# A change to a kernel

A Trainium2 kernel in Tile. Each change is traced through the code before it is run; then its result is given, and at the end why.

## The inputs

From the reference program:

~~~python
kernel_name = 'mk_xattn_ffn_d2_seqx_r8_ca89b7'
~~~

The reference program's inputs, by name, type and shape:

~~~text
x: float32 [64, 128, 128]
fside_BxSxS_0: float32 [64, 128, 128]
ctx_1024: float32 [64, 120, 128]
L0_xattn_Wq: float32 [128, 128]
L0_xattn_bq: float32 [128]
L0_xattn_Wk: float32 [128, 128]
L0_xattn_bk: float32 [128]
L0_xattn_Wv: float32 [128, 128]
L0_xattn_bv: float32 [128]
L0_xattn_Wp: float32 [128, 128]
L0_xattn_bp: float32 [128]
L0_ffn_wqkv: float32 [24, 128]
L0_ffn_w1: float32 [8, 704, 128]
L0_ffn_w2: float32 [8, 128, 352]
L1_xattn_W_q: float32 [128, 128]
L1_xattn_b_q: float32 [128]
L1_xattn_W_k: float32 [128, 128]
L1_xattn_b_k: float32 [128]
L1_xattn_W_v: float32 [128, 128]
L1_xattn_b_v: float32 [128]
L1_xattn_W_o: float32 [128, 128]
L1_xattn_b_o: float32 [128]
L1_ffn_Wg: float32 [8, 128]
L1_ffn_bg: float32 [8]
L1_ffn_W1: float32 [8, 64, 128]
L1_ffn_W2: float32 [8, 128, 64]
~~~

## The kernel

This version passes the check below. Parts that the changes do not touch are left out, as marked.

~~~python
from contextlib import ExitStack
import concourse.bass as bass
import concourse.tile as tile
from concourse import mybir
from concourse.masks import make_identity
from concourse._compat import with_exitstack
F32 = mybir.dt.float32
I32 = mybir.dt.int32
AF = mybir.ActivationFunctionType
ALU = mybir.AluOpType
AX = mybir.AxisListType
PSUM = bass.MemoryType.PSUM
ET = mybir.EngineType
ORDERED = {ET.PE, ET.Activation, ET.DVE, ET.Pool}
B = 64
GB = 4
NG = B // GB
S = 128
D = 128
# ... lines 20 to 23 left out
KF = 128
KC = 120
E = 8
ROW = D + E
F = 352
NF = 3
TT = 256
CAP = B * S + TT
NTL = (2 * B * S + E * (TT - 1)) // TT
GA = 10
NA = (2 * GA * GB * S - E * (TT - 1)) // TT
R = 64
# ... lines 36 to 39 left out
def transformer_kernel(ctx, tc, a, out):
    nc = tc.nc
    const = ctx.enter_context(tc.tile_pool(name="const", bufs=1))
    resid = ctx.enter_context(tc.tile_pool(name="resid", bufs=1))
    xg = []
# ... lines 45 to 52 left out
    begin.enter_context(tc.manual_schedule(engines=ORDERED | {ET.SP}))
# ... lines 54 to 58 left out
    def load_const(name, shape, src):
        t = const.tile(shape, F32, name=f"c_{name}", tag=f"c_{name}")
        nc.sync.dma_start(t, src)
        return t
# ... lines 63 to 74 left out
    rows = ctx.enter_context(tc.tile_pool(name="rows", bufs=2))
    class Norm:
# ... lines 77 to 81 left out
        def stats(self, b):
            if self.n < 2:
                if b % GB == 0:
                    self.halves[b // GB] = stat.tile(
                        [S, GB, 6], F32, name=f"st{self.n}", tag=f"st{self.n}", bufs=3
                    )
                nc.vector.bn_stats(self.halves[b // GB][:, b % GB, :], xg[b // GB][:, b % GB, :])
                return
            st = stat.tile([S, 6], F32, name="st", tag="st")
            nc.vector.bn_stats(st, xg[b // GB][:, b % GB, :])
            nc.vector.bn_aggr(self.mv[:, b, :], st)
# ... lines 93 to 120 left out
        def roots(self, b0, b1):
            if self.n < 2:
                for g in range(b0 // GB, b1 // GB):
                    self.put_together(g)
                return
            r = self.rstd[:, b0:b1]
            nc.gpsimd.tensor_scalar(r, self.mv[:, b0:b1, 1], EPS, 1.0, ALU.add, ALU.mult)
            nc.gpsimd.tensor_tensor(r, r, power.to_broadcast([S, b1 - b0]), ALU.pow)
            nc.gpsimd.tensor_scalar(
                self.mv[:, b0:b1, 0], self.mv[:, b0:b1, 0], -1.0, 1.0, ALU.mult, ALU.mult
            )
        def normed(self, g, pool=rows, bufs=2, width=D, xn=None, js=range(GB)):
            if xn is None:
                xn = pool.tile([S, GB, width], F32, name="xn", tag="xn", bufs=bufs)
            for j in js:
                b = g * GB + j
                nc.gpsimd.tensor_scalar(
                    xn[:, j, :D], xg[g][:, j, :], self.mv[:, b, 0:1], self.rstd[:, b : b + 1],
                    ALU.add, ALU.mult,
                )
            return xn
# ... lines 142 to 145 left out
    norms = [Norm(n) for n in range(4)]
# ... lines 147 to 161 left out
    def keys_of(w, src, g, n0, pk):
        nc.tensor.matmul(
            pk[:, : GB * n0], lhsT=w["wk"], rhs=src.rearrange("d b k -> d (b k)"),
            start=True, stop=True,
        )
        for v in range(NV):
            nc.scalar.activation(
                K2[g % 2][:, v, :, 0:n0], pk[:, : GB * n0].rearrange("p (b k) -> p b k", b=GB),
                AF.Identity, bias=w["bk"][:, v : v + 1], scale=kmask[:, v : v + 1],
            )
# ... lines 172 to 185 left out
    def attention(layer, w, norm, first, aside):
# ... lines 187 to 190 left out
        with ExitStack() as es:
            work = es.enter_context(tc.tile_pool(name=f"work{layer}", bufs=2))
# ... lines 193 to 200 left out
            src, q4s, xnTs, ps_, pavs, pts, ots, normed = {}, {}, {}, {}, {}, {}, {}, {}
            def loads(g):
                n = KF if first else KC
                t = work.tile([D, GB, n], F32, name="kvT", tag="kvT")
# ... lines 205 to 220 left out
            def mtile():
                return banks.tile([128, 512], F32, name="bank", tag="bank")
# ... lines 223 to 338 left out
            def round_(ba, bc, rnd):
                one, two = ((0, 2), (1, 3)) if rnd % 2 == 0 else ((1, 3), (0, 2))
# ... lines 341 to 358 left out
            def values(b, v):
# ... lines 360 to 364 left out
                for i in range(2):
                    for c, (_, n) in enumerate(chunks):
# ... lines 367 to 373 left out
            def out1(b):
                ov = rows.tile([128, NV * S], F32, name="ov", tag="ov")
                nc.scalar.copy(ov, pavs.pop(b)[:, : NV * S])
                ots[b] = ov
            def out2(b):
                ov = ots.pop(b)
# ... lines 380 to 387 left out
                nc.vector.tensor_tensor(
                    o, pt[:, :, 0:HD], rs.unsqueeze(2).to_broadcast([S, H, HD]), ALU.mult
                )
                pts[b] = o
            def out3(b):
                pt = mtile()
                nc.tensor.transpose(pt[:, :S], pts.pop(b).rearrange("q h d -> q (h d)"), ident)
# ... lines 395 to 397 left out
            def out4(b):
                po = mtile()
                nc.tensor.matmul(po[:, :D], lhsT=oTs.pop(b), rhs=w["wo"], start=True, stop=True)
                pos_[b] = po
            def out5(b):
                xr = xg[b // GB][:, b % GB, :]
                nc.vector.tensor_tensor(xr, xr, pos_.pop(b)[:, :D], ALU.add)
                aside.made(b)
            def norm_of(g):
                if g < NG:
                    normed[g] = norm.normed(g)
                    biased(g)
            def biased(g):
                nc.gpsimd.tensor_tensor(
                    xg[g], xg[g], w["bo"].unsqueeze(1).to_broadcast([S, GB, D]), ALU.add
                )
            if first:
# ... lines 415 to 428 left out
            for it in range(B + 5):
                def on(back, *steps):
                    b = it - back
                    if 0 <= b < B:
                        for f in steps:
                            f(b)
                def rounds(*which):
                    ba = it if it < B else None
                    bc = it - 2 if 0 <= it - 2 < B else None
# ... lines 438 to 440 left out
                if first and it % GB == 2:
                    norm_of(it // GB + 2)
                if 2 <= it <= B + 1:
                    ps_[it - 2] = work.tile([128, nc_, 4, 512], F32, name="p", tag="p")
# ... lines 445 to 448 left out
                if first:
# ... lines 450 to 464 left out
                    aside.end(it, work, mtile)
                else:
                    on(3, *vals)
                    rounds(0, 1)
                    aside.piece(mtile)
                    if it < GB - 1:
                        prep_batch(it + 1)
                    prep(it, 0)
                    on(4, out3)
                    on(3, out2)
                    on(5, out4)
                    aside.call(it, mtile)
                    prep(it, 1)
# ... lines 478 to 488 stand in the diff
                    aside.fetch_for(it)
                    aside.call(it, mtile)
                ps_.pop(it - 3, None)
                yield
            aside.rest(mtile)
    QM = 2 * GB
    order = const.tile([128, E], F32, name="order")
    for e in range(E):
        nc.vector.memset(order[:, e : e + 1], float(E - e))
    class Router:
        def __init__(self, pool, layer, norm, nlog, wr, logits, chosen, xnT_of, parts, when=(8, 9)):
# ... lines 500 to 502 left out
            self.logits, self.chosen, self.xnT_of, self.parts = logits, chosen, xnT_of, parts
            self.lg, self.rows, self.mtile, self.t = {}, {}, None, -1
            self.done, self.last, self.probe = 0, [], None
            self.gens = [self.back(), self.front(), self.sent()]
            self.due = [0, 0, 0]
        def call(self, probe, mtile):
            self.mtile, self.probe = mtile, probe
            self.t += 1
            for k, gen in enumerate(self.gens):
                if self.due[k] <= self.t:
                    self.due[k] = next(gen, 1 << 30)
        def rest(self, mtile):
            self.mtile = mtile
            self.t = 1 << 20
            while min(self.due) < 1 << 30:
                self.call(None, mtile)
        def sent(self):
            while self.last or min(self.due[:2]) < 1 << 30:
                if self.last:
                    self.last.pop(0)(self.probe)
                yield self.t + (2 if self.t < 2 * B else 1)
        def front(self):
            for q, gs in enumerate(self.parts):
                for u, g in enumerate(gs):
                    made_at, at = self.when
                    yield 2 * (GB * g + made_at)
                    self.norm.roots(GB * g, GB * g + GB)
                    made = self.norm.normed(g, self.rp, 6, ROW)
                    yield 2 * (GB * g + at)
                    xnT = self.xnT_of(g)
                    self.norm.turned(made, self.mtile(), xnT)
                    yield 2 * (GB * g + at) + 1
# ... lines 535 to 539 left out
                    self.rows[q].append(made)
# ... lines 541 to 551 left out
        def back(self):
            for q, gs in enumerate(self.parts):
                while self.done <= q:
                    yield 0
                n = len(gs) * GB
                lg = self.lg.pop(q)[:, :n, :]
                l = []
                yield from self.logits(self, lg, n, l)
                yield from self.best(l[0], n, l)
                yield from self.chosen(self, gs[0] * GB, n, self.rows.pop(q), *l[1:])
        def tl(self, name, n, w=E):
            return self.rp.tile([S, QM, w], F32, name=name, tag=name)[:, :n, :]
        def best(self, lg, n, l):
            tl = self.tl
            def wide(x):
                return x.to_broadcast([S, n, E])
            order_b = order.unsqueeze(1).to_broadcast([S, n, E])
            def first_at(l, m, name):
                eq = tl("eq", n)
                nc.vector.tensor_tensor(eq, l, wide(m), ALU.is_equal)
                nc.vector.tensor_tensor(eq, eq, order_b, ALU.mult)
                at = tl("at", n, 1)
                nc.vector.tensor_reduce(at, eq, AX.X, ALU.max)
                one = tl(name, n)
                nc.vector.tensor_tensor(one, order_b, wide(at), ALU.is_equal)
                return one
            m1, m2 = tl("m1", n, 1), tl("m2", n, 1)
            nc.vector.tensor_reduce(m1, lg, AX.X, ALU.max)
# ... lines 580 to 583 left out
            nc.vector.tensor_scalar(cap, one1, -BIG, BIG / 2.0, ALU.mult, ALU.add)
            rest = tl("rest", n)
            nc.vector.tensor_tensor(rest, lg, cap, ALU.min)
            nc.vector.tensor_reduce(m2, rest, AX.X, ALU.max)
# ... lines 588 to 591 left out
            nc.vector.tensor_tensor(e2, m2, m1, ALU.subtract)
# ... lines 593 to 595 left out
        def shares(self, e2, n, of=1.0):
            s1, s2 = self.tl("s1", n, 1), self.tl("s2", n, 1)
            nc.vector.tensor_scalar(s1, e2, 1.0 / of, 1.0 / of, ALU.mult, ALU.add)
            nc.vector.reciprocal(s1, s1)
            nc.vector.tensor_tensor(s2, e2, s1, ALU.mult)
            return s1, s2
    def logits0(rt, mix, n, l):
        shape = [S, n, E, E]
        q = mix[:, :, 0:E].unsqueeze(3).to_broadcast(shape)
        k = mix[:, :, E : 2 * E].unsqueeze(2).to_broadcast(shape)
        v = mix[:, :, 2 * E : 3 * E].unsqueeze(2).to_broadcast(shape)
        p = rt.rp.tile([S, QM, E, E], F32, name="pp", tag="pp")[:, :n]
        r1, r2 = rt.tl("r1", n), rt.tl("r2", n)
        nc.gpsimd.tensor_tensor(p, q, k, ALU.mult)
        yield 0
        nc.vector.tensor_reduce(r1, p, AX.X, ALU.max)
        nc.gpsimd.tensor_tensor(p, p, r1.unsqueeze(3).to_broadcast(shape), ALU.subtract)
# ... lines 613 to 615 left out
        nc.vector.tensor_reduce(r1, p, AX.X, ALU.add)
        nc.gpsimd.tensor_tensor(p, p, v, ALU.mult)
        yield 0
        nc.vector.tensor_reduce(r2, p, AX.X, ALU.add)
        yield 0
        nc.vector.reciprocal(r1, r1)
        nc.vector.tensor_tensor(r2, r2, r1, ALU.mult)
        l.append(r2)
    def logits1(rt, lg, n, l):
        nc.vector.tensor_tensor(lg, lg, bg.unsqueeze(1).to_broadcast([S, n, E]), ALU.add)
        l.append(lg)
        yield 0
    hbm = ctx.enter_context(tc.tile_pool(name="hbm", bufs=1, space=bass.MemoryType.DRAM))
    xs = hbm.tile([E * CAP, ROW], F32, name="xs", tag="xs")
    ys = hbm.tile([NTL * TT, D], F32, name="ys", tag="ys")
    place = ctx.enter_context(tc.tile_pool(name="place", bufs=1))
    at = place.tile([S, B, 2], I32, name="at", tag="at")
    posns = place.tile([S, 2, B], F32, name="posns", tag="posns")
    chosen = place.tile([S, 2, B, E], F32, name="chosen", tag="chosen")
    spacer = place.tile([1, 1], F32, name="spacer", tag="spacer")
    zero = place.tile([S, 2, ROW], F32, name="zero", tag="zero")
    nc.vector.memset(zero, 0.0)
# ... lines 638 to 641 left out
    def behind(ins, earlier):
        for e in earlier:
            tc.add_manual_dep(ins.ins, e.ins.name, AFTER, reason="rows of one array")
    def scatter(probe, j, k, xn):
# ... lines 646 to 649 left out
        s = nc.gpsimd.indirect_dma_start(
            xs, bass.IndirectOffsetOnAxis(at[:, j, k : k + 1], 0), xn, None
        )
        if scatters:
            tc.declare_no_dep(s.ins, group="scatters", reason="rows of their own")
        behind(s, [scatters[-DEEP] if len(scatters) >= DEEP else spare[0]])
        tc.add_to_no_dep_group("scatters", s.ins)
        scatters.append(s)
    def dispatch(rt, q0, n, made, one1, one2, e2):
        m = rt.tl("m", n)
        nc.vector.tensor_tensor(m, one1, one2, ALU.add)
        two = [rt.tl(f"share{k}", n) for k in range(2)]
        for k, (one, share) in enumerate(zip((one1, one2), rt.shares(e2, n))):
            nc.gpsimd.tensor_copy(chosen[:, k, q0 : q0 + n, :], one)
            nc.gpsimd.tensor_tensor(two[k], one, share.to_broadcast([S, n, E]), ALU.mult)
        for u, xn in enumerate(made):
            part = slice(u * GB, u * GB + GB)
            nc.gpsimd.tensor_tensor(xn[:, :, D:], two[0][:, part, :], two[1][:, part, :], ALU.add)
        yield 0
        pm = rt.mtile()[:, : 2 * n * E].rearrange("p (u q e) -> p u q e", u=2, e=E)
        for u, w in enumerate((upper, ones)):
# ... lines 671 to 681 left out
        nc.vector.tensor_tensor_scan(
            sums[:, 1:], flat, zero[:, 0, : E * n], 0.0, ALU.add, ALU.add
# ... lines 684 to 687 left out
        nc.vector.tensor_tensor(start, filled[-1] if filled else first_row, low[:, :, 0], ALU.subtract)
        after = place.tile([S, E], F32, name=f"filled_{q0}", tag=f"filled_{q0}")
        nc.vector.tensor_tensor(after, start, high[:, :, n - 1], ALU.add)
        filled.append(after)
        yield 0
        row = rt.rp.tile([S, E, QM], F32, name="row", tag="row")[:, :, :n]
        nc.vector.tensor_tensor(row, low, counts[:, 0], ALU.add)
        nc.vector.tensor_tensor(row, row, start.unsqueeze(2).to_broadcast([S, E, n]), ALU.add)
        yield 0
        for k, one in enumerate((one1, one2)):
            nc.vector.tensor_tensor(one, one, row.rearrange("p e q -> p q e"), ALU.mult)
            pos = posns[:, k, q0 : q0 + n]
            nc.vector.tensor_reduce(pos, one, AX.X, ALU.add)
            nc.vector.tensor_copy(at[:, q0 : q0 + n, k], pos)
        for j in range(n):
            rt.last.append(lambda probe, j=j: [scatter(probe, q0 + j, k, made[j // GB][:, j % GB, :]) for k in range(2)])
    lists_ = ctx.enter_context(tc.tile_pool(name="lists", bufs=1))
    back = place.tile([S, B, 2], I32, name="back", tag="back")
# ... lines 706 to 711 stand in the diff
            skip_runtime_bounds_check_because="it is clamped where it is made",
        )
    def tiles_before(top, name, more):
        shape = [S, E, CAP // TT]
        count, nt = small(f"count_{name}", [S, E]), small(f"nt_{name}", [S, E])
        nc.vector.tensor_tensor(count, top, first_row, ALU.subtract)
        if not more:
            nc.vector.tensor_scalar(count, count, float(TT - 1), None, ALU.subtract)
        used = small("used", shape)
        nc.vector.tensor_tensor(
            used, count.unsqueeze(2).to_broadcast(shape), steps256.unsqueeze(1).to_broadcast(shape),
            ALU.is_gt,
        )
        nc.vector.tensor_reduce(nt, used, AX.X, ALU.add)
        return nt
    def summed(nt, name):
        begin = small(f"begin_{name}", [S, 1 + E])
        nc.vector.memset(begin[:, 0:1], 0.0)
        nc.vector.tensor_tensor_scan(begin[:, 1:], nt, zero[:, 0, :E], 0.0, ALU.add, ALU.add)
        return begin
    def tile_list(name, n, begin, off):
        shape = [1, n, E]
        ge = small(f"ge_{name}", shape)
        te, tr = small(f"te_{name}", [1, n]), small(f"tr_{name}", [1, n])
        none = small(f"none_{name}", [1, n])
        t = tiles[:, :n]
        nc.vector.tensor_tensor(
            ge, t.unsqueeze(2).to_broadcast(shape),
            begin[0:1, :E].unsqueeze(1).to_broadcast(shape), ALU.is_ge,
        )
        nc.vector.tensor_reduce(te, ge, AX.X, ALU.add)
        yield
        nc.vector.tensor_scalar(te, te, 1.0, None, ALU.subtract)
        nc.vector.tensor_tensor(ge, ge, off[0:1, :].unsqueeze(1).to_broadcast(shape), ALU.mult)
        yield
        nc.vector.tensor_reduce(tr, ge, AX.X, ALU.max)
        nc.vector.tensor_tensor(none, t, begin[0:1, E:].to_broadcast([1, n]), ALU.is_ge)
        nc.vector.tensor_scalar(none, none, float(E * CAP), None, ALU.mult)
        yield
        nc.vector.scalar_tensor_tensor(tr, t, float(TT), tr, ALU.mult, ALU.add)
        nc.vector.tensor_tensor(tr, tr, none, ALU.add)
        nc.vector.tensor_scalar(tr, tr, float(E * CAP - TT), None, ALU.min)
        yield
        te_i, tr_i = small(f"te_i_{name}", [1, n], I32), small(f"tr_i_{name}", [1, n], I32)
        nc.vector.tensor_copy(te_i, te)
# ... lines 757 to 762 stand in the diff
        nt = tiles_before(filled[GA // 2 - 1], "a", False)
        yield
        begin_a = summed(nt, "a")
        off = small("off_a", [S, E])
        nc.vector.scalar_tensor_tensor(off, begin_a[:, :E], -float(TT), first_row, ALU.mult, ALU.add)
        yield
        yield from tile_list("a", NA, begin_a, off)
        while len(filled) < NG // 2:
            yield
        top = filled[-1]
        nt = tiles_before(top, "b", True)
        yield
# ... lines 775 to 817 stand in the diff
                s = work.tile([128, GB, NS, S], F32, name="q4", tag="q4", bufs=3)
                return s.rearrange("p b s q -> p (b s q)")
# ... lines 820 to 829 stand in the diff
            x, y = (s[:, n + TT * k : n + TT * (k + 1)].rearrange("p (h d) -> p h d", h=2) for k in range(2))
            xT_of[t] = s[:, n + 2 * TT : n + 3 * TT]
            share = s[:, n + 3 * TT : n + 3 * TT + 2].rearrange("p (h d) -> p h d", h=2)
            first_ = scatters[2 * GA * GB - DEEP : 2 * GA * GB]
            assert len(first_) == DEEP
            for dst, src in ((x, xs[bass.ds(r, TT), :D]), (share, xs[bass.ds(r, TT), bass.ds(e + D, 1)])):
                f = nc.sync.dma_start(dst, src.rearrange("(h p) d -> p h d", p=S))
                if t < NA:
                    tc.declare_no_dep(f.ins, group="scatters", reason="rows of the first groups")
                    behind(f, first_)
                    tc.add_to_no_dep_group("scatters", f.ins)
                if dst is x:
                    nc.sync.dma_start(
                        w.rearrange("p c f -> p (c f)"),
                        a["w12"][bass.ds(e, 1)].rearrange("e p f -> p (e f)"),
                    )
            w_of[t], x_of[t], share_of[t], y_of[t] = w, x, share, y
        def zeros(e):
            r = value(TILES["top"][:, e : e + 1], E * CAP - TT)
            z = nc.sync.dma_start(xs[bass.ds(r, TT)].rearrange("(h p) d -> p h d", p=S), zero)
            tc.declare_no_dep(z.ins, group="scatters", reason="rows of no token")
            tc.add_to_no_dep_group("scatters", z.ins)
        def turn(t):
            x = x_of.pop(t)
            pt = mtile()[:, :TT]
# ... lines 855 to 857 left out
        def hidden(t):
            w, xT = w_of[t], xT_of.pop(t)
            p = work.tile([128, 2, 4, 512], F32, name="p", tag="p").rearrange("p c a n -> p (c a n)")
            hT = p[:, : NF * TT].rearrange("p (c t) -> p c t", c=NF)
            for c in range(NF):
# ... lines 863 to 867 left out
                sa = p[:, (NF + c) * TT : (NF + c + 1) * TT]
                nc.scalar.activation(sa, ph[:, 0, :], AF.Silu)
                nc.vector.tensor_tensor(hT[:, c, :], sa, ph[:, 1, :], ALU.mult)
            hT_of[t] = hT
        def project(t):
            w, hT = w_of.pop(t), hT_of.pop(t)
            po = mtile()[:, : 2 * D].rearrange("p (h d) -> p h d", h=2)
            for h in range(2):
                for c in range(NF):
                    nc.tensor.matmul(
                        po[:, h, :], lhsT=hT[:, c, h * S : (h + 1) * S], rhs=w[:, c, 256:],
                        start=(c == 0), stop=(c == NF - 1),
                    )
# ... lines 881 to 888 stand in the diff
                for _ in range(2):
# ... lines 890 to 905 stand in the diff
            yield
        yield
        fetch(2)
        turn(0)
        for t in range(NTL):
            if t + 1 < NTL:
                turn(t + 1)
            hidden(t)
            if t:
                project(t - 1)
# ... lines 916 to 923 stand in the diff
            yield
        project(NTL - 1)
    class Ahead:
        def ahead(self, it):
            for b in range(*((4, 8), (8, 12), (12, 13), (13, 14))[it] if it < 4 else (it + 10, it + 11)):
                if b < B:
                    self.lead(b)
    class Aside0(Ahead):
        def __init__(self):
            parts = [(2 * k, 2 * k + 1) for k in range(NG // 2)]
            self.steps, self.probe = lists(), None
            self.router = Router(rp, 0, norms[1], 3 * E, wr0, logits0, dispatch, self.xnT_of, parts)
        def xnT_of(self, g):
            return self.router.rp.tile([D, GB * S], F32, name="xnT", tag="xnT", bufs=1)
        def lead(self, b):
            norms[0].stats(b)
            if b % GB == GB - 1:
                norms[0].roots(b + 1 - GB, b + 1)
        def begin(self):
            self.xn = rows.tile([S, GB, D], F32, name="xn", tag="xn", bufs=2)
            norms[0].alone(0, 1, self.xn)
            norms[0].alone(1, GB, self.xn)
        def normed(self, j):
            return self.xn
        def made(self, b):
            norms[1].stats(b)
        def call(self, it, mtile):
# ... lines 951 to 956 stand in the diff
                next(self.tiles)
        def rest(self, mtile):
            for _ in self.tiles:
                pass
    rp = ctx.enter_context(tc.tile_pool(name="route", bufs=1))
    wr0 = const.tile([D, 3 * E], F32, name="c_wqkvT", tag="c_wqkvT")
    aside0 = Aside0()
    steps = attention(0, l0, norms[0], True, aside0)
    next(steps)
    l0.update(attention_weights("a0_", ("wq", "bq")))
    hmask = load_const("hmask", [128, NS], a["hmask"])
    next(steps)
    l0.update(attention_weights("a0_", ("wv", "bv")))
    smask = load_const("smask", [128, NV], a["smask"])
    load_x(1)
    next(steps)
    l0.update(attention_weights("a0_", ("wo", "bo")))
# ... lines 974 to 976 left out
    upper = load_const("upper", [128, 128], a["upper"])
    ones = load_const("ones", [128, 128], a["ones"])
    first_row = load_row("first_row", E)
    spare.append(
        nc.sync.dma_start(xs[E * CAP - TT :].rearrange("(h p) d -> p h d", p=S), zero)
    )
    aside0.begin()
    zeros_and_ones(VS[1][0])
    next(steps)
    begin.close()
    for g in range(4, NG):
        load_x(g)
    l1 = attention_weights("a1_")
# ... lines 990 to 997 stand in the diff
        for _ in range(B - 2):
            next(steps)
    with tc.manual_schedule(engines=ORDERED | {ET.SP}):
        for _ in steps:
# ... lines 1002 to 1008 stand in the diff
                nc.gpsimd.memset(t, 0.0)
                self.gates.append(t)
            parts = [(2 * k, 2 * k + 1) for k in range(GA // 2)] + [(g,) for g in range(GA, NG)]
            self.router = Router(
                rp, 1, norms[3], E, wr1, logits1, self.weigh, self.xnT_of, parts, (8.5, 9.5)
            )
            self.work = self.experts()
        def fetch(self, n):
            for b in range(self.b, min(self.b + n, B)):
                if b % 2 == 0:
                    self.got[b // 2] = self.pool.tile([S, 2, 2, D], F32, name="yb", tag="yb", bufs=5)
                y = self.got[b // 2]
                for k in range(2):
                    nc.gpsimd.indirect_dma_start(
                        y[:, k, b % 2, :], None, ys,
                        bass.IndirectOffsetOnAxis(back[:, b, k : k + 1], 0),
                    )
            self.b = min(self.b + n, B)
        def lead(self, b):
            if b % 2 == 0:
                j, y = b % GB, self.got.pop(b // 2)
                x = xg[b // GB][:, j : j + 2, :]
# ... lines 1031 to 1052 stand in the diff
        def weigh(self, rt, q0, n, made, one1, one2, e2):
            t = self.gates[0]
            self.gates.reverse()
            for one, s in zip((one1, one2), rt.shares(e2, n, 2.0)):
                nc.vector.tensor_tensor(one, one, s.to_broadcast([S, n, E]), ALU.mult)
            nc.vector.tensor_tensor(t[:, :n, :E], one1, one2, ALU.add)
            for u in range(n // GB):
                self.ready.append((q0 // GB + u, t[:, u * GB : u * GB + GB, :]))
            yield 0
        def experts(self):
            for g in range(NG):
                while not self.ready:
                    yield
                of, gates = self.ready.pop(0)
# ... lines 1067 to 1071 left out
                xnT = self.xnTs.pop(g)
# ... lines 1073 to 1080 left out
                pg = [self.mtile().rearrange("p (c t) -> p c t", c=4) for _ in range(GB)]
                for c in range(4):
                    for j in range(GB):
                        r = slice(32 * j, 32 * j + 32)
# ... lines 1085 to 1087 left out
                for j in range(GB):
                    h = hT[:, :, j * S : (j + 1) * S]
                    nc.vector.tensor_tensor(h, h, pg[j], ALU.mult)
                yield
                for j0 in range(0, GB, 2):
# ... lines 1093 to 1099 left out
                    x = xg[g][:, j0 : j0 + 2, :]
                    nc.vector.tensor_tensor(x, x, po, ALU.add)
                    if j0:
                        nc.sync.dma_start(
                            out[g * GB : (g + 1) * GB].rearrange("b p d -> p b d"), xg[g]
                        )
                    yield
        def call(self, it, mtile):
            self.router.call(None, mtile)
        def piece(self, mtile):
            self.mtile = mtile
            next(self.work, None)
        def rest(self, mtile):
            self.mtile = mtile
            while next(self.work, self) is not self:
                for _ in range(3):
# ... lines 1116 to 1125 stand in the diff
def _laid_out(inp):
    import numpy as np
    A = {k: np.asarray(v) for k, v in inp.items()}
    def moved(w):
        w = w.reshape(-1, NV, 4, 2 * HD)[:, ::-1]
        return w.transpose(0, 2, 1, 3).reshape(-1, D)
    heads = np.arange(D).reshape(4, NV, 2, HD)
    hm, km, sm = (np.zeros((D, n), np.float32) for n in (NS, NV, NV))
    for v in range(NV):
        km[heads[:, 1 - v].ravel(), v] = 1.0
        sm[np.arange(4) * 32 + 16 * v, v] = 1.0
# ... lines 1137 to 1142 left out
    k = moved(c.reshape(B * KC, D)).reshape(B, KC, 1, D)
    o["ctx_k"] = np.where(km.T > 0, k, sm.T).transpose(3, 2, 0, 1)
    v = np.zeros((B, KC, H // 2, 2, 32), np.float32)
    for i in range(2):
        v[:, :, :, i, 16 * i : 16 * i + HD] = c.reshape(B, KC, H // 2, 2, HD)[:, :, :, i]
        v[:, :, :, i, 16 * i + HD] = 1.0
    o["ctx_v"] = v.reshape(B, KC, H * 32).transpose(1, 0, 2)
    o["hmask"], o["kmask"], o["smask"] = hm, km, sm
    for p, l, names, tr in (
        ("a0_", "L0_xattn_", ("Wq", "bq", "Wk", "bk", "Wv", "bv", "Wp", "bp"), False),
        ("a1_", "L1_xattn_", ("W_q", "b_q", "W_k", "b_k", "W_v", "b_v", "W_o", "b_o"), True),
    ):
        wq, bq, wk, bk, wv, bv, wo, bo = (A[l + n] for n in names)
        if tr:
            wq, wk, wv, wo = wq.T, wk.T, wv.T, wo.T
        o[p + "wq"], o[p + "wk"] = moved(wq), moved(wk)
        o[p + "bq"] = np.where(hm > 0, moved(bq).T, np.float32(0.0))
        o[p + "bk"] = np.where(km > 0, moved(bk).T, sm)
        o[p + "wv"], o[p + "bv"] = wv, bv
        o[p + "wo"], o[p + "bo"] = wo, bo
    o["wqkvT"] = A["L0_ffn_wqkv"].T
    w1 = np.zeros((E, D, 2, NF * 128), np.float32)
    w1[..., :F] = A["L0_ffn_w1"].reshape(E, 2, F, D).transpose(0, 3, 1, 2)
    w2 = np.zeros((E, NF * 128, D), np.float32)
    w2[:, :F] = A["L0_ffn_w2"].transpose(0, 2, 1)
    w12 = np.concatenate(
        [w1.reshape(E, D, 2, NF, 128).transpose(0, 1, 3, 2, 4).reshape(E, D, NF, 256),
         w2.reshape(E, NF, 128, D).transpose(0, 2, 1, 3)], axis=3,
    )
    o["w12"] = w12.reshape(E, D, NF * 384)
    o["upper"] = np.triu(np.ones((128, 128), np.float32), 1)
    o["ones"] = np.ones((128, 128), np.float32)
    o["steps256"] = np.arange(CAP // TT, dtype=np.float32) * TT
    t = np.zeros((4, 32, 4, 2, 64), np.float32)
# ... lines 1177 to 1183 stand in the diff
    o["lw1T"] = A["L1_ffn_W1"].transpose(2, 0, 1).reshape(D, E * R)
    o["lw2T"] = A["L1_ffn_W2"].transpose(0, 2, 1).reshape(E * R, D)
    return {k: np.ascontiguousarray(v) for k, v in o.items()}
def kernel(**inputs):
    import concourse.bacc as _bacc
    from concourse.bass_utils import run_bass_kernel_spmd as _run
    nc = _bacc.Bacc("TRN2", target_bir_lowering=False, num_devices=1)
    arrays, args = {}, {}
    for name, v in _laid_out(inputs).items():
        arrays[f"in_{name}"] = v
        args[name] = nc.dram_tensor(
            f"in_{name}", v.shape, mybir.dt.from_np(v.dtype), kind="ExternalInput"
        ).ap()
    out = nc.dram_tensor("out_x", (B, S, D), F32, kind="ExternalOutput").ap()
# ... lines 1198 to 1201 left out
~~~

## The check

Each version is built for the chip and then run in the instruction-level simulator with its race detector on. The run must end, and the outputs must be finite and agree with the reference within bounds. A version can fail by a data race, a semaphore race, a deadlock, NaN or inf, wrong values, a read of memory that it has not written, or a refusal by the build. The simulator fills memory that was never written with NaN and refuses most reads of bytes that still belong to an earlier tile. Tile gives a tile its slot at its first write; tiles of one tag take their slots in the order in which the code first writes them, while other ready work may be reordered; a deadlock over slots is found when the kernel is built. The race detector takes semaphore waits and drains, with what follows from them, as order. Queue order serves between TensorE's matmuls and transposes, except in the row-tile case below; on another engine it does not order a compute instruction's write after an earlier compute instruction's read, whatever the distance. It also counts as data races, when nothing orders them, two engines on one PSUM bank and 32-partition quadrant, reads included; two matmuls from different row tiles of one tiling mode into one bank and quadrant; and two Pool instructions in which different Q7 cores both read or both write the same 16 partitions, the cores being counted from each operand's start partition. A wait on an engine's compute instruction covers its earlier compute instructions. Most reads of SBUF or PSUM bytes last written under another tensor's name are refused, padding included.

## Change 1, to the kernel above

~~~diff
--- before.py
+++ after.py
@@ -478,11 +478,10 @@
                     on(1, shift)
                     on(5, out5)
                     aside.ahead(it)
-                    if it == GB - 1 or it > GB and it % GB == 1:
+                    if it > GB and it % GB == 1:
                         norm_of(it // GB + 1)
-                    if it == 1:
-                        biased(0)
                     if it == GB - 1:
+                        normed[1] = READY[1]
                         prep_x(1)
                         prep_q(1, 0)
                         prep_q(1, 1)
@@ -706,6 +705,9 @@
     def small(name, shape, dt=F32):
         return lists_.tile(shape, dt, name=name, tag=name)
     TILES = {}
+    U = CAP // TT
+    ROUND = 1.5 * 2**23
+    row_number = lists_.tile([128, 1], F32, name="row_number", tag="row_number")
     def value(ap, most):
         return nc.values_load(
             ap, engines=(ET.SP,), min_val=0, max_val=most,
@@ -757,6 +759,41 @@
         nc.vector.tensor_copy(tr_i, tr)
         TILES[name] = te_i, tr_i
         yield
+    def tile_list_by_number(s, n):
+        shape = [S, U, E]
+        u = steps256.unsqueeze(2).to_broadcast(shape)
+        one, at_ = small("one", shape), small("used", [S, E, U])
+        one_, at_ = (t.rearrange("p a b -> p (a b)") for t in (one, at_))
+        at = at_.rearrange("p (u e) -> p u e", e=E)
+        s256, n256 = small("s256", [S, E]), small("n256", [S, E])
+        nc.vector.tensor_scalar(s256, s, float(TT), None, ALU.mult)
+        nc.vector.tensor_scalar(n256, n, float(TT), None, ALU.mult)
+        nc.vector.tensor_tensor(one, u, s256.unsqueeze(1).to_broadcast(shape), ALU.is_ge)
+        yield
+        nc.vector.tensor_tensor(at, n256.unsqueeze(1).to_broadcast(shape), u, ALU.is_gt)
+        nc.vector.tensor_tensor(one, one, at, ALU.mult)
+        yield
+        nothing = zero.rearrange("p h d -> p (h d)")[:, : U * E]
+        nc.vector.tensor_tensor_scan(at_, one_, nothing, 0.0, ALU.add, ALU.add)
+        nc.vector.tensor_tensor(at_, at_, one_, ALU.mult)
+        yield
+        nc.vector.tensor_scalar(at_, at_, row_number[:, 0:1], None, ALU.is_equal)
+        te, tr = small("te_b", [S, 1]), small("tr_b", [S, 1])
+        te_i, tr_i = small("te_i_b", [S, 1], I32), small("tr_i_b", [S, 1], I32)
+        yield
+        nc.vector.tensor_tensor(one, at, order.unsqueeze(1).to_broadcast(shape), ALU.mult)
+        nc.vector.tensor_reduce(te, one_, AX.X, ALU.add)
+        yield
+        nc.vector.tensor_tensor(one, at, u, ALU.mult)
+        nc.vector.tensor_reduce(tr, one_, AX.X, ALU.add)
+        yield
+        nc.vector.tensor_scalar(te, te, -1.0, float(E), ALU.mult, ALU.add)
+        nc.vector.scalar_tensor_tensor(tr, te, float(CAP), tr, ALU.mult, ALU.add)
+        nc.vector.tensor_scalar(tr, tr, float(E * CAP - TT), None, ALU.min)
+        nc.vector.tensor_scalar(te, te, float(E - 1), None, ALU.min)
+        nc.vector.tensor_copy(te_i, te)
+        nc.vector.tensor_copy(tr_i, tr)
+        TILES["b"] = te_i, tr_i
     def lists():
         while len(filled) < GA // 2:
             yield
@@ -775,43 +812,56 @@
         in_a, cut = small("in_a", [S, E]), small("cut", [S, 1 + E])
         nc.vector.tensor_scalar(cut, begin_a, float(NA), None, ALU.min)
         nc.vector.tensor_tensor(in_a, cut[:, 1:], cut[:, :E], ALU.subtract)
-        nc.vector.tensor_tensor(nt, nt, in_a, ALU.subtract)
-        begin_b = summed(nt, "b")
-        yield
-        off, two = small("off_b", [S, E]), small("two", [S, E])
-        nc.vector.tensor_tensor(two, in_a, begin_b[:, :E], ALU.subtract)
-        nc.vector.scalar_tensor_tensor(off, two, float(TT), first_row, ALU.mult, ALU.add)
+        yield
         top_i = small("top_i", [1, E], I32)
         nc.vector.tensor_copy(top_i, top[0:1, :])
         TILES["top"] = top_i
-        yield
-        yield from tile_list("b", NTL - NA, begin_b, off)
-        first, more, move = small("first", [S, E]), small("more", [S, E]), small("move", [S, E])
+        yield from tile_list_by_number(in_a, nt)
+        first, move = small("first", [S, E]), small("move", [S, E])
         nc.vector.scalar_tensor_tensor(first, in_a, float(TT), first_row, ALU.mult, ALU.add)
         nc.vector.scalar_tensor_tensor(move, begin_a[:, :E], float(TT), first_row, ALU.mult, ALU.subtract)
-        nc.vector.tensor_tensor(more, two, begin_a[:, :E], ALU.add)
-        nc.vector.tensor_scalar(more, more, float(NA), -float(TT), ALU.subtract, ALU.mult)
+        wide = [S, B, E]
         for k in range(2):
-            got = []
-            for n, col in enumerate((first, move, more)):
+            got, pos = [], posns[:, k]
+            for n, col in enumerate((first, move, order)):
                 yield
-                prod, by = small("prod", [S, B, E]), small(f"by_{n}", [S, B])
-                nc.vector.tensor_tensor(
-                    prod, chosen[:, k], col.unsqueeze(1).to_broadcast([S, B, E]), ALU.mult
-                )
+                prod, by = small("prod", wide), small(f"by_{n}", [S, B])
+                nc.vector.tensor_tensor(prod, chosen[:, k], col.unsqueeze(1).to_broadcast(wide), ALU.mult)
                 yield
                 nc.vector.tensor_reduce(by, prod, AX.X, ALU.add)
                 got.append(by)
             yield
-            at_, move_, more_ = got
-            nc.vector.tensor_tensor(at_, posns[:, k], at_, ALU.is_ge)
-            nc.vector.tensor_tensor(more_, more_, at_, ALU.mult)
-            nc.vector.tensor_tensor(move_, move_, more_, ALU.add)
-            nc.vector.tensor_tensor(back[:, :, k], move_, posns[:, k], ALU.add)
+            at_, move_, o = got
+            hi, u, prod = small("hi", [S, B]), small("u", [S, B]), small("prod", wide)
+            nc.vector.tensor_scalar(hi, pos, 1.0 / TT, (TT - 1) / 2.0 / TT, ALU.mult, ALU.subtract)
+            nc.vector.tensor_scalar(hi, hi, ROUND, None, ALU.add)
+            nc.vector.tensor_scalar(hi, hi, ROUND, None, ALU.subtract)
+            yield
+            nc.vector.scalar_tensor_tensor(u, o, float(U), hi, ALU.mult, ALU.add)
+            nc.vector.tensor_scalar(u, u, float(U * E), None, ALU.subtract)
+            nc.vector.tensor_tensor(
+                prod, order.unsqueeze(1).to_broadcast(wide), o.unsqueeze(2).to_broadcast(wide), ALU.is_gt
+            )
+            yield
+            nc.vector.tensor_tensor(prod, prod, u.unsqueeze(2).to_broadcast(wide), ALU.add)
+            nc.vector.tensor_tensor(prod, prod, in_a.unsqueeze(1).to_broadcast(wide), ALU.max)
+            yield
+            nc.vector.tensor_tensor(prod, prod, nt.unsqueeze(1).to_broadcast(wide), ALU.min)
+            nc.vector.tensor_reduce(u, prod, AX.X, ALU.add)
+            yield
+            nc.vector.tensor_tensor(u, u, hi, ALU.subtract)
+            nc.vector.scalar_tensor_tensor(u, u, float(TT), pos, ALU.mult, ALU.add)
+            nc.vector.tensor_tensor(move_, move_, pos, ALU.add)
+            nc.vector.tensor_tensor(at_, pos, at_, ALU.is_ge)
+            yield
+            nc.vector.tensor_tensor(u, u, move_, ALU.subtract)
+            nc.vector.tensor_tensor(u, u, at_, ALU.mult)
+            nc.vector.tensor_tensor(back[:, :, k], u, move_, ALU.add)
     SLOTS = 5
+    READY = []
     def tile_stage(work, mtile):
         w_of, x_of, xT_of, hT_of, share_of, y_of = {}, {}, {}, {}, {}, {}
-        probes = [None]
+        probes, written, groups, ybs = [None], [], set(), []
         zeros_left = list(range(E))
         def slot(t):
             if t % SLOTS < 3:
@@ -820,10 +870,10 @@
             s = work.tile([128, GB, H // 2, 2, 32], F32, name="vc", tag="vc")
             return s.rearrange("p b h i w -> p (b h i w)")
         def fetch(t):
-            name, u = ("a", t) if t < NA else ("b", t - NA)
-            te_i, tr_i = TILES[name]
-            e = value(te_i[:, u : u + 1], E - 1)
-            r = value(tr_i[:, u : u + 1], E * CAP - TT)
+            te_i, tr_i = TILES["a" if t < NA else "b"]
+            u = (slice(0, 1), slice(t, t + 1)) if t < NA else (slice(t - NA, t - NA + 1), slice(0, 1))
+            e = value(te_i[u], E - 1)
+            r = value(tr_i[u], E * CAP - TT)
             s = slot(t)
             n = NF * 3 * 128
             w = s[:, :n].rearrange("p (c f) -> p c f", c=NF)
@@ -881,8 +931,49 @@
             y, share = y_of.pop(t), share_of.pop(t)
             for h in range(2):
                 nc.vector.tensor_scalar(y[:, h, :], po[:, h, :], share[:, h, :], None, ALU.mult)
-            nc.sync.dma_start(ys[t * TT : (t + 1) * TT].rearrange("(h p) d -> p h d", p=S), y)
+            w = nc.sync.dma_start(ys[t * TT : (t + 1) * TT].rearrange("(h p) d -> p h d", p=S), y)
+            if "reads" in groups:
+                tc.declare_no_dep(w.ins, group="reads", reason="other tiles")
+            groups.add("writes")
+            tc.add_to_no_dep_group("writes", w.ins)
+            written.append(w)
             probes.append(y[0:1, 0, 0:1])
+        def first_results(t):
+            u, step = divmod(t - NA - E - 1, E)
+            if not 0 <= u < 4:
+                return
+            if step == 0:
+                y = work.tile([D, GB, KF], F32, name="kvT", tag="kvT")
+                y = y.rearrange("d b k -> d (b k)").rearrange("p (k b d) -> p k b d", k=2, b=2)
+                ybs.append(y)
+                last = written[: NA + E * (u + 1)][-SLOTS:]
+                for b in range(2):
+                    for k in range(2):
+                        g = nc.gpsimd.indirect_dma_start(
+                            y[:, k, b, :], None, ys,
+                            bass.IndirectOffsetOnAxis(back[:, 2 * u + b, k : k + 1], 0),
+                        )
+                        tc.declare_no_dep(g.ins, group="writes", reason="other tiles")
+                        behind(g, last)
+                        groups.add("reads")
+                        tc.add_to_no_dep_group("reads", g.ins)
+            elif step == 1:
+                y = ybs.pop()
+                x = xg[u // 2][:, 2 * u % GB : 2 * u % GB + 2, :]
+                for k in range(2):
+                    nc.gpsimd.tensor_tensor(x, x, y[:, k], ALU.add)
+            elif step == 2:
+                for b in range(2):
+                    norms[2].stats(2 * u + b)
+            elif step == 3 and u % 2:
+                g = u // 2
+                norms[2].roots(g * GB, g * GB + GB)
+                READY.append(norms[2].normed(g))
+            elif step == 4 and u % 2:
+                g = u // 2
+                nc.gpsimd.tensor_tensor(
+                    xg[g], xg[g], l1["bo"].unsqueeze(1).to_broadcast([S, GB, D]), ALU.add
+                )
         def between(t):
             rt = aside0.router
             if min(rt.due) < 1 << 30:
@@ -890,16 +981,21 @@
                     rt.call(probes[-1], mtile)
             elif zeros_left and "top" in TILES:
                 zeros(zeros_left.pop(0))
-            next(aside0.steps, None)
+            for _ in range(2 if "b" in TILES else 1):
+                next(aside0.steps, None)
+            if t == NA + E:
+                for _ in aside0.steps:
+                    pass
+            first_results(t)
             if t == NA:
                 kvT = work.tile([D, GB, KF], F32, name="kvT", tag="kvT")
                 kvT = kvT.rearrange("d b k -> d (b k)")[:, : GB * KC]
                 kvT = kvT.rearrange("d (b k) -> d b k", b=GB)
                 nc.sync.dma_start(kvT, a["ctxT"][:, 0:GB, :])
                 probes[0] = kvT
+            if t == NA + 4:
+                keys_of(l1, probes[0], 0, KC, mtile())
             if t == NA + 6:
-                keys_of(l1, probes[0], 0, KC, mtile())
-            if t == NA + 10:
                 values_of(l1, probes[0], 0, KC, mtile())
         for t in range(2):
             fetch(t)
@@ -916,8 +1012,8 @@
             if t + 3 < NTL:
                 if t + 3 == NA:
                     assert len(filled) == NG // 2 and not zeros_left
-                    for _ in aside0.steps:
-                        pass
+                    while "b" not in TILES:
+                        next(aside0.steps)
                 fetch(t + 3)
             if t > 2:
                 between(t)
@@ -951,6 +1047,11 @@
             self.router.call(self.probe, mtile)
             next(self.steps, None)
         def end(self, it, work, mtile):
+            for t in range(2 * (it - GB), 2 * (it - GB) + 2):
+                if 0 <= t < NTL:
+                    nc.sync.dma_start(
+                        ys[t * TT : (t + 1) * TT].rearrange("(h p) d -> p h d", p=S), zero[:, :, :D]
+                    )
             if it == B - 2:
                 self.tiles = tile_stage(work, mtile)
             if it >= B - 2:
@@ -990,8 +1091,9 @@
     wr1 = load_const("wgT", [D, E], a["wgT"])
     bg = load_row("bg", E)
     lw1 = load_const("lw1T", [D, E * R], a["lw1T"])
+    nc.sync.dma_start(row_number, a["row_number"])
     steps256 = load_row("steps256", CAP // TT)
-    tiles = load_const("tiles", [1, NTL], a["tiles"])
+    tiles = load_const("tiles", [1, NA], a["tiles"])
     select = load_const("select", [128, 4, 128], a["select"])
     lw2 = load_const("lw2T", [128, 4, D], a["lw2T"].rearrange("(c p) d -> p c d", p=128))
     with tc.manual_schedule(engines=ORDERED):
@@ -1002,7 +1104,7 @@
             pass
     class Aside1:
         def __init__(self, pool):
-            self.pool, self.got, self.b, self.xn = pool, {}, 0, None
+            self.pool, self.got, self.b, self.xn = pool, {}, 2 * GB, READY[0]
             self.xnTs, self.gates, self.ready = {}, [], []
             for k in range(2):
                 t = pool.tile([S, QM, 32], F32, name=f"gates_{k}", tag=f"gates_{k}")
@@ -1031,22 +1133,18 @@
                 for k in range(2):
                     nc.gpsimd.tensor_tensor(x, x, y[:, k], ALU.add)
             norms[2].stats(b)
-            if b < GB:
-                if b % 2:
-                    norms[2].roots(b - 1, b + 1)
-                    self.xn = norms[2].normed(0, xn=self.xn, js=(b % GB - 1, b % GB))
-            elif b % GB == GB - 1:
+            if b % GB == GB - 1:
                 norms[2].roots(b + 1 - GB, b + 1)
         def normed(self, j):
             return self.xn
         def made(self, b):
             norms[3].stats(b)
         def ahead(self, it):
-            for b in ((2, 3), (), (4, 5), (6, 7), (8, 9), (10, 11))[it] if it < 6 else (it + 6,):
+            for b in ((), (8,), (9,), (10,), (11,), ())[it] if it < 6 else (it + 6,):
                 if b < B:
                     self.lead(b)
         def fetch_for(self, it):
-            self.fetch(2 if it < 5 else 1)
+            self.fetch(2 if it == 0 else 1)
         def xnT_of(self, g):
             self.xnTs[g] = self.pool.tile([D, GB * S], F32, name="xnT", tag="xnT", bufs=4)
             return self.xnTs[g]
@@ -1116,10 +1214,6 @@
                     self.router.call(None, mtile)
     with ExitStack() as es:
         aside1 = Aside1(es.enter_context(tc.tile_pool(name="yb", bufs=1)))
-        aside1.fetch(3)
-        aside1.lead(0)
-        aside1.lead(1)
-        aside1.fetch(1)
         with tc.manual_schedule(engines=ORDERED):
             for _ in attention(1, l1, norms[2], False, aside1):
                 pass
@@ -1177,7 +1271,8 @@
     for e in range(E):
         t[:, e, e // 2, e % 2, :] = 1.0
     o["select"] = t.reshape(128, 4, 128)
-    o["tiles"] = np.arange(NTL, dtype=np.float32).reshape(1, -1)
+    o["tiles"] = np.arange(NA, dtype=np.float32).reshape(1, -1)
+    o["row_number"] = np.arange(1, 129, dtype=np.float32).reshape(-1, 1)
     o["first_row"] = np.arange(E, dtype=np.float32) * CAP
     o["wgT"] = A["L1_ffn_Wg"].T
     o["bg"] = A["L1_ffn_bg"]
~~~

### Trace

1. Hunks in order.
 - Attention: layer 1 no longer calls `norm_of(1)` at `it == 3` or `biased(0)` at `it == 1`. It sets `normed[1] = READY[1]`.
 - Lists: `U`, `ROUND` and tile `row_number` [128,1] appear. `tile_list_by_number` adds tags `one`, `s256`, `n256` and reuses `used`, and TILES["b"] becomes [S,1], one tile per partition.
 - `lists()`: `back` is computed by clamping, with tags `hi` and `u`.
 - `fetch`: list b is indexed by partition.
 - `project`: each ys write joins group "writes".
 - `first_results`: gathers into tag `kvT`, adds to xg, uses norms[2], fills READY.
 - `between`, the drain points and the keys/values times change.
 - `end`: zeros go into ys.
 - Loads: `row_number` is added and `tiles` shrinks to NA.
 - Aside1 starts at batch 8 with new lead/fetch schedules. The prologue fetches go, and the host arrays change to match.

2. Constants: CAP = 8448, U = 33, NTL = 18424 // 256 = 71, NA = 8200 // 256 = 32, so list b holds 39 tiles. They need partitions 0 to 38 of 128. `zero` has 272 elements per partition and the scan reads U*E = 264.

3. Is every byte of the new list written before it is read? `one` and `at` both cover all 33*8 elements. The view `at` is (u e), while the tile is declared [E, U]; both flatten to 264. The earlier tile under tag `used` was last read by `tensor_reduce(nt, used...)`, earlier in code order, so the slot frees. `row_number` is loaded by the added DMA under its own name, and the host supplies (128, 1). `order` is memset over all 8 columns.

4. Values of list b. `one` is 1 where s <= u < n. The scan numbers these places from 1 in order (u, e), and the multiply clears the rest. On partition p only number p+1 survives. Then te = 8 - (8 - e) = e and tr = e*8448 + 256u. With no match, te = 8 gives tr = 67584, cut to 67328, and te is cut to 7. Both lie inside the limits given to `value`. Since `nt` is no longer reduced by `in_a`, n is the total per expert, as this formula needs.

5. Does `back` agree with that numbering? `hi` takes pos/256 - 255/512. The fraction lies within ±0.4981, so adding and subtracting 1.5*2^23 yields floor(pos/256) = 33e + u. With o = 8 - e, `u` is 33(8-e) + 33e + u - 264 = u. `order > o` means e' < e. The clamped sum is therefore rank plus sum of `in_a`. That sum is 32, because the first 10240 rows hold at least 32 full tiles. The result is 256*(32+rank) plus the offset in the tile, and rows below `first` take `move_ + pos`. The two agree. All row and tile numbers stay far below 2^24.

6. Generator timing. At t = 29 `while "b" not in TILES: next(aside0.steps)` stops before exhaustion, since work follows TILES["b"]. The assertion on `zeros_left` depends on when "top" appears: two yields after `nt` both before and after the change. At t = 40 the steps are drained, so all of `back` is written in code before the first gather at t = 41.

7. Can an early gather read a ys row not yet written? Gather u runs at t = 41 + 8u, for batches 2u and 2u+1. A token takes two different experts, so each batch adds at most 128 rows to one expert, and the rows are below 256(u+1). Hence the tile number in the expert is at most u. The order (u, e) puts such a b tile at rank below 8(u+1), index at most 39 + 8u. `project(t - 1)` has then traced indices to 40 + 8u. For u = 0 `last` is writes 35 to 39, for u = 3 it is 59 to 63. The scan lines that order batches within an expert are partly left out; the printed `low`, `start` and `counts` read as batch order.

8. Are five dependencies enough? The Trainium skill's DMA page states that completion is not FIFO per issuing engine. But y of tile t is `s[:, n + 256 : n + 512]` in its slot, and slots repeat every five tiles: three of `q4`, two of `vc`. The fetch of t+5 waits for the slot's release, which includes the write of t. Write t+5 follows that fetch through turn, hidden, project and the multiply. Five consecutive writes end all five chains.

9. Do removed dependencies open a race? Later writes skip only group "reads", and the gathers' actual rows are in finished tiles. The gathers skip only group "writes". The zero writes belong to no group, run at it = 4 to 39, and each precedes its tile's real write by an ordinary WAW dependency. Aside1's gathers declare nothing, so they keep their dependencies on the ys writes.

10. `kvT`, two slots: the context tile at t = 32 is read at 36 and 38, and gather tiles follow at 41, 49, 57, 65. [128,512] splits into 2*2*128, all written by four gathers before the adds. Batches 2u%4 give 0, 2, 0, 2 in xg[0], xg[0], xg[1], xg[1]. The last needed step is t = 69, below 71. Each group goes adds, stats, roots, normed, then the `bo` add, replacing the removed `biased` calls once each. Pool touches only SBUF here, from partition 0.

11. `xn` in `rows`, two slots: READY[0] at t = 52, READY[1] at t = 68. The third comes at it = 5 in layer 1, after group 0's preparation, so no slot cycle forms. The gather's wait on Pool depends on SP writes and DVE work already traced, so that queue cannot close a circle.

12. Aside1: batches 8 and 9 are fetched at it = 0, lead(8) is at 1; 10 and 11 at 1 and 2, lead(10) at 3; 12 and 13 at 3 and 4, lead(12) at 6. In steady state leads take it+6 and fetches it+9, within five `yb` slots. lead(11) at it = 4 finishes the roots before `norm_of(2)` at 5; lead(15) precedes `norm_of(3)` within it = 9. The prologue lines that take `aside.normed` are left out; it still returns a full tile.

13. Space: `one` adds 1056 bytes, `hi` and `u` 512, while `ge_b` (1248) and five 156-byte lists go. On balance there is no growth. SP's register load from partitions 1 to 38 is new; the Trainium skill does not say whether such a load is limited, and nothing printed forbids it.

14. The forecast is a pass. The riskiest new access is the gather from ys while later tiles are still written; `last = written[: NA + E * (u + 1)][-SLOTS:]` with `behind(g, last)` closes it. What remains uncertain is the partition-indexed register load and the left-out ordering lines.

Verdict before the run: it passes the check (chance of passing: 77 in 100).

### Result

The version failed with a data race.

~~~text
RaceCondition: Single-core race (core 0)
READ(ys_133) without proper synchronization with prior op WRITE(ys_133) that updates DMAHW2_49 to 592, but this READ only waited on DMAHW2_49 >= 576. Both are SDMA packets (numbered per (queue, engine) ring, over the whole run, in the order their producers registered them): prior is packets on HWDGE queue of SP (qSPDynamicHW) engines 0,1,2,3,4,5,6,7,8,9,10,11,12,13,14,15 (#290 on engine 0); current is packet #128 on SWDGE queue 0 (qPoolDynamic) engine 0: different DMA queues, and nothing but a waited semaphore orders packets across queues. Remedy: wait the earlier DMA's semaphore before issuin [cut]
Prior Instruction I-11509 :  SP DMACopy wait:S[DVE_49]>=1493 out=[dt.float32@ys_133_set+720896:[[128, 128], [16384, 2], [1, 128]]] in=[dt.float32@q4_11319_set+1408:[[2048, 128], [128, 2], [1, 128]]] queue=qSPDynamicHW mode=Copy oob_is_err=True cce_op=AluOpType.bypass single_packet=False ant_dge_precooked=True  update:S[DMAHW2_49]+=16
Current Instruction I-12303 :  PL DMACopy wait:S[DVE_49]>=1509 out=[dt.float32@kvT_12300_set:[[512, 128], [1, 128]]] in=[dt.float32@ys_133_set:[[128, 18176], [1, 128]], dt.int32@back_146_set:[[128, 128], [1, 1]], R[Pool_last_index_12301]] queue=qPoolDynamic mode=Copy oob_is_err=True cce_op=AluOpType.bypass single_packet=False ant_dge_precooked=False  update:S[DMASW0_49]+=16
~~~

## Trying a fix

The READ is the first gather of `first_results`: `back` column 0 into `kvT`, at t = 41, u = 0. The prior WRITE starts at element 720896 = 22 * 256 * 128, so it is the `project` write of tile 22. It raises DMAHW2_49 to 592; the READ's order reaches only 576. The Remedy text is cut. `declare_no_dep(g.ins, group="writes", ...)` drops the tracked dependency on write 22, and `last` names only writes 35 to 39. Step 8 lets slot reuse carry the rest. Yet likely no wait of the gather carries that landing in `ys` to it. A repair must give the gather every traced `ys` write. Deleting that declaration does so for all four u, while later writes still skip "reads".

~~~diff
--- before.py
+++ after.py
@@ -954,5 +954,4 @@
                             bass.IndirectOffsetOnAxis(back[:, 2 * u + b, k : k + 1], 0),
                         )
-                        tc.declare_no_dep(g.ins, group="writes", reason="other tiles")
                         behind(g, last)
                         groups.add("reads")
~~~

Each gather now keeps its ordinary dependencies on all `ys` writes traced before it, tile 22 included, up to tile 40 for u = 0. Those writes need SP, DVE, PE and ACT work that stands earlier in the code and waits for no later Pool gather, so no circle forms; no space is added. Later writes remain free of "reads", which rests on the row bound of step 7. A race there, or a value fault hidden so far, is the remaining risk. Chance of passing: 77 in 100.

The patched version passed the check.

The run confirms that ordinary tracking of the `ys` writes covers the gathers; it was not run on a chip. The patch cures the fault. "A repair must give the gather every traced `ys` write" is false: step 7 needs indices to 39 + 8u only. Each gather u now also waits for write 40 + 8u, giving up that overlap. `behind(g, last)` and group "writes" are left without use.

## Why change 1 failed

The rule is that only a waited semaphore orders packets on different DMA queues; the checker's message states it. Before the change every gather from `ys` stood in `Aside1` and kept all its tracked dependencies on the `ys` writes. The new gathers of `first_results` drop them.

The chip is unclear. The Trainium skill's DMA page says a semaphore increment lands after all earlier writes of that engine, and these transfers use all sixteen, which helps only where the gather waits, directly or through a chain of waits, for a later DMA on those engines. It also warns that in-flight DMAs sharing a semaphore can fill a count early.

The trace in hindsight. Step 8 went wrong. It asked the right question and closed it with "The fetch of t+5 waits for the slot's release, which includes the write of t", and from that "Five consecutive writes end all five chains". It never checked that the gather, which declares no dependency on group "writes", still waits for those five writes.

The printed code showed the risk: `declare_no_dep` removes 41 writes (tiles 0 to 40) from the first gather, of which it may read tiles 0 to 39, and `[-SLOTS:]` names only 5, all of them in that same group.

Step 9 repeats the error with "the gathers' actual rows are in finished tiles", and step 14 names `behind(g, last)` as what closes the risk. The row arithmetic of step 7 holds, as far as the printed lines show. It bounds which writes are needed; it does not order them. The patched version showed no second fault.

To carry over. When a change drops tracked dependencies between DMA writes and a later DMA that reads their bytes, check that every write it may read is covered by a wait for its completion, direct or through a chain of waits. Without a wait for the write's completion, reuse of its SBUF source slot may show only that the source was read.
